# A change to a kernel

A Trainium2 kernel in raw Bass. Each change is traced through the code before it is run; then its result is given, and at the end why.

## The inputs

The reference program's inputs, by name, type and shape:

~~~text
x: float32 [8, 256, 256]
itok_BxS_0_999: int32 [8, 256]
itok_BxS_0_4: int32 [8, 256]
cond_512: float32 [8, 128]
cond_64: float32 [8, 64]
fside_Bx32_0: float32 [8, 32]
mask_BxS_ik0: int32 [8, 256]
L0_cond_pw_g: float32 [250, 256]
L0_cond_pw_b: float32 [250, 256]
L0_cond_cp_g: float32 [5, 256]
L0_cond_cp_b: float32 [5, 256]
L0_cond_tm_g: float32 [5, 256]
L0_cond_tm_b: float32 [5, 256]
L0_cond_ms_g: float32 [3, 256]
L0_cond_ms_b: float32 [3, 256]
L0_cond_mem_W1: float32 [128, 256]
L0_cond_mem_b1: float32 [256]
L0_cond_mem_W2: float32 [256, 256]
L0_cond_mem_b2: float32 [256]
L0_cond_mem_g: float32 [256]
L0_cond_mem_be: float32 [256]
L0_cond_noi_W1: float32 [64, 256]
L0_cond_noi_b1: float32 [256]
L0_cond_noi_W2: float32 [256, 256]
L0_cond_noi_b2: float32 [256]
L0_cond_noi_g: float32 [256]
L0_cond_noi_be: float32 [256]
L0_cond_res_W1: float32 [32, 256]
L0_cond_res_b1: float32 [256]
L0_cond_res_W2: float32 [256, 256]
L0_cond_res_b2: float32 [256]
L0_cond_res_g: float32 [256]
L0_cond_res_be: float32 [256]
L0_cond_int_W1: float32 [1536, 256]
L0_cond_int_b1: float32 [256]
L0_cond_int_W2: float32 [256, 256]
L0_cond_int_b2: float32 [256]
L0_cond_int_g: float32 [256]
L0_cond_int_be: float32 [256]
L0_cond_aw: float32 [6]
L0_attn_W_qkv: float32 [256, 768]
L0_attn_b_qkv: float32 [768]
L0_attn_W_proj: float32 [256, 256]
L0_attn_b_proj: float32 [256]
L0_cond2_k_aff_w: float32 [256, 128]
L0_cond2_k_aff_b: float32 [256]
L0_cond2_k_w: float32 [256, 256]
L0_cond2_k_b: float32 [256]
L0_cond2_o_aff_w: float32 [256, 128]
L0_cond2_o_aff_b: float32 [256]
L0_cond2_o_w: float32 [256, 256]
L0_cond2_o_b: float32 [256]
L0_ffn_Wqkv: float32 [6, 256, 3072]
L0_ffn_q_scale: float32 [6, 64]
L0_ffn_k_scale: float32 [6, 64]
L0_ffn_Wo: float32 [6, 1024, 256]
L0_ffn_ln_g: float32 [6, 256]
L0_ffn_ln_b: float32 [6, 256]
L0_ffn_W1: float32 [6, 256, 1364]
L0_ffn_b1: float32 [6, 1364]
L0_ffn_W2: float32 [6, 682, 256]
L0_ffn_b2: float32 [6, 256]
~~~

## The kernel

This version passes the check below. Parts that the changes do not touch are left out, as marked.

~~~python
from contextlib import ExitStack
import numpy as np
import concourse.bass as bass
import concourse.mybir as mybir
from concourse.alu_op_type import AluOpType as ALU
F32 = mybir.dt.float32
BF16 = mybir.dt.bfloat16
I32 = mybir.dt.int32
ACT = mybir.ActivationFunctionType
AX = mybir.AxisListType
P = 128
B, N, D = 8, 256, 256
NU = N // P
KT = D // P
LANES = ("pe", "act", "dve", "pool", "sp")
class Stretch:
    def __init__(self, nc, ctx, name, counts, steps):
        self.name, self.steps, self.new = name, steps, {}
        self.old = counts.get(name, {})
        self.eng = dict(zip(LANES, (nc.tensor, nc.scalar, nc.vector, nc.gpsimd, nc.sync)))
        self.carrier = ctx.enter_context(nc.semaphore(f"{name}_carrier"))
        self.sem = {lane: ctx.enter_context(nc.semaphore(f"{name}_{lane}")) for lane in LANES}
        self.per = {lane: self.old.get(("per", lane), 1) for lane in LANES}
        self.base, self.count, self.seen = {}, {}, {}
        if steps:
            for lane in LANES:
                self.eng[lane].sem_inc(self.sem[lane], self.per[lane])
    def begin(self, step=0):
        self.step, self.base, self.seen = step, {}, {}
        self.count = {lane: 0 for lane in LANES}
    def mark(self, lane, instruction, *name):
        self.count[lane] += 1
        assert name not in self.new or self.new[name] == (lane, self.count[lane]), name
        self.new[name] = (lane, self.count[lane])
        instruction.then_inc(self.sem[lane], 1)
        return instruction
    def wait(self, lane, *name, back=0):
        maker, at = self.old.get(name, ("pe", 1))
        at -= back * self.per[maker]
        if self.old and self.seen.get((lane, maker), -10**9) >= at:
# ... lines 41 to 48 stand in the diff
    def wait_unit(self, lane, name, unit, units):
        if unit < 0:
            if self.steps:
                self.wait(lane, name, unit + units, back=1)
        else:
            self.wait(lane, name, unit)
    def end(self):
        for lane in LANES:
            self.new["per", lane] = max(self.count[lane], 1)
        Stretch.made[self.name] = self.new
NH, HD = 16, 16
NTILE = 4
SLOT = 32
INT_IN = 6
FQ = NTILE * P
def conditioned_blocks(nc, ctx, counts, io, ident, eps_ln, state, resid):
    def sb(name, shape, dt=F32):
        return ctx.enter_context(nc.sbuf_tensor(name, shape, dt))
    banks = [ctx.enter_context(nc.psum_tensor(f"bank{k}", [P, 512], F32)) for k in range(8)]
    ids = sb("ids", [P, 3, NU * B], I32)
    w_int1 = sb("w_int1", [P, 2 * INT_IN, D])
    w_mix = sb("w_mix", [P, 8, D])
    w_int2 = sb("w_int2", [P, KT, D])
    w_qk = sb("w_qk", [P, KT, 2 * FQ])
    w_v = sb("w_v", [P, KT, D])
    w_proj = sb("w_proj", [P, KT, D])
    k_w, o_w = sb("k_w", [P, KT, D]), sb("o_w", [P, KT, D])
# ... lines 76 to 78 left out
    s_t = [sb(f"s_t{m}", [w, B]) for m, w in enumerate((128, 64, 32))]
    m_w1 = [sb(f"m_w1{m}", [w, D]) for m, w in enumerate((128, 64, 32))]
    m_w2 = [sb(f"m_w2{m}", [P, KT, D]) for m in range(3)]
    m_rows = sb("m_rows", [B, 3, 3, D])
# ... lines 83 to 88 left out
    m_hid = sb("m_hid", [P, KT, B])
    m_out, m_norm = sb("m_out", [B, D]), sb("m_norm", [B, D])
    m_stat, m_mv, m_sd, m_rs = sb("m_stat", [B, 6]), sb("m_mv", [B, 2]), sb("m_sd", [B, 1]), sb("m_rs", [B, 1])
    m_t = sb("m_t", [P, 3, KT, B])
    int_bias = sb("int_bias", [P, KT, B])
    style = sb("style", [P, 4, B])
    k_sq, o_sq = sb("k_sq", [P, KT, D]), sb("o_sq", [P, KT, D])
    eps_mod = sb("eps_mod", [P, 1])
    dma = ctx.enter_context(nc.semaphore("dma_front"))
    pre = Stretch(nc, ctx, "front_setup", counts, 0)
    body = Stretch(nc, ctx, "front", counts, B)
    pre.begin()
# ... lines 101 to 111 left out
    for dst, src, w in ((rows, "rows", P), (aw, "aw", P), (m_rows, "m_rows", B)):
        d = dst[:, :] if len(dst.shape) == 2 else dst.ap().rearrange(flat[len(dst.shape)])
        nc.scalar.dma_start(d, io[src].broadcast_to([w, io[src].shape[1]])).then_inc(dma, 16)
# ... lines 115 to 123 left out
    for lane in ("pe", "act", "dve", "pool"):
        pre.eng[lane].wait_ge(dma, n)
    pre.mark("dve", nc.vector.tensor_reduce(amax[:, :], aw[:, :], AX.X, ALU.max, negate=True), "amax")
    pre.wait("act", "amax")
    pre.mark("act", nc.scalar.activation(mix[:, :], aw[:, :], ACT.Exp, bias=amax[:, :], accum_out=esum[:, :]),
             "mix_exp")
    pre.wait("dve", "mix_exp")
    pre.mark("dve", nc.vector.reciprocal(erec[:, :], esum[:, :]), "erec")
    pre.wait("dve", "erec")
    pre.mark("dve", nc.vector.tensor_scalar(mix[:, :], mix[:, :], erec[:, 0:1], None, ALU.mult), "mix")
    pre.wait("dve", "mix")
    for dst, blk in ((0, 0), (2, 1), (6, 5)):
        nc.vector.tensor_scalar(w_mix[:, dst:dst + 2, :], w_int1[:, 2 * blk:2 * blk + 2, :],
                                mix[:, blk:blk + 1], None, ALU.mult)
    pre.mark("dve", nc.vector.tensor_scalar(w_mix[:, 4:6, :], w_int1[:, 4:6, :], mix[:, 2:3], None, ALU.mult),
             "w_mix", 2)
    for blk in (3, 4):
        pre.wait("dve", "w_mix", blk - 1)
        for kt in range(KT):
            m = nc.vector.scalar_tensor_tensor(out=w_mix[:, 4 + kt, :], in0=w_int1[:, 2 * blk + kt, :],
                                               scalar=mix[:, blk:blk + 1], in1=w_mix[:, 4 + kt, :],
                                               op0=ALU.mult, op1=ALU.add)
        pre.mark("dve", m, "w_mix", blk)
    for m3 in range(3):
        if m3:
            pre.wait("pe", "m_hid", m3 - 1)
        for mt in range(KT):
            m = nc.tensor.matmul(banks[0][:, mt * B:(mt + 1) * B], m_w1[m3][:, mt * P:(mt + 1) * P],
# ... lines 152 to 156 left out
        for mt in range(KT):
            m = nc.scalar.activation(m_hid[:, mt, :], banks[0][:, mt * B:(mt + 1) * B], ACT.Silu,
                                     bias=fcols[:, 2 * m3 + mt:2 * m3 + mt + 1])
# ... lines 160 to 163 left out
        for kt in range(KT):
            m = nc.tensor.matmul(banks[1][0:B, 0:D], m_hid[:, kt, :], m_w2[m3][:, kt, :],
# ... lines 166 to 168 left out
        pre.mark("dve", nc.vector.tensor_tensor(m_out[:, :], banks[1][0:B, 0:D], m_rows[:, m3, 0, :], ALU.add),
# ... lines 170 to 190 left out
        for kt in range(KT):
# ... lines 192 to 199 left out
    for mt in range(KT):
# ... lines 201 to 207 left out
    for mt in range(KT):
# ... lines 209 to 212 left out
        for mt in range(KT):
# ... lines 214 to 236 left out
    hid = sb("hid_t", [P, KT, N])
# ... lines 238 to 250 left out
    x1 = sb("x1_t", [P, KT, N])
# ... lines 252 to 259 left out
    dma_x = ctx.enter_context(nc.semaphore("dma_x"))
    dma_g = [ctx.enter_context(nc.semaphore(f"dma_g{k}")) for k in range(3)]
    def W(lane, *name, **kw):
        body.wait(lane, *name, **kw)
# ... lines 264 to 275 left out
        for kt in range(KT):
# ... lines 277 to 295 left out
    with nc.Fori(0, B) as b:
# ... lines 297 to 357 left out
        for mt in range(KT):
# ... lines 359 to 364 left out
        for mt in range(KT):
# ... lines 366 to 389 left out
        for half, (dst, nm) in enumerate(((q_t, "q"), (k_t, "k"))):
            for c in range(2):
# ... lines 392 to 406 left out
                for t2 in range(2):
                    t = 2 * c + t2
                    m = A.activation(dst[:, t, :], bank[:, t2 * N:(t2 + 1) * N], ACT.Identity,
                                     bias=fcols[:, 16 + half * NTILE + t:][:, 0:1])
# ... lines 411 to 427 left out
        for kt in range(KT):
# ... lines 429 to 460 left out
        def scores(i):
# ... lines 462 to 525 left out
        stages = (scores, softmax, flip_p, weigh)
# ... lines 527 to 544 left out
        for mt in range(KT):
# ... lines 546 to 553 left out
        for mt in range(KT):
# ... lines 555 to 598 left out
        for u in range(NU):
            kh = kx[:, u, :].rearrange("p (h d) -> p h d", d=HD)
            dve(VT(prod.ap(), kh.unsqueeze(2).broadcast_to([P, NH, NH, HD]),
                   kh.unsqueeze(1).broadcast_to([P, NH, NH, HD]), ALU.mult), "hp", u)
            dve(V.tensor_reduce(sc.ap(), prod.ap(), AX.X, ALU.add), "hs", u)
            dve(V.tensor_reduce(scm[:, :], sc.ap(), AX.X, ALU.max), "hm", u)
            dve(VT(sc.ap(), sc.ap(), scm[:, :].unsqueeze(2).broadcast_to([P, NH, NH]), ALU.subtract), "hd", u)
# ... lines 606 to 608 left out
            dve(V.tensor_reduce(scs[:, :], sc.ap(), AX.X, ALU.add), "hsum", u)
            dve(V.reciprocal(scr[:, :], scs[:, :]), "hrec", u)
            dve(VT(sc.ap(), sc.ap(), scr[:, :].unsqueeze(2).broadcast_to([P, NH, NH]), ALU.mult), "hw", u)
            kd = kx[:, u, :].rearrange("p (j d) -> p d j", d=HD)
            dve(VT(prod.ap(), sc.ap().unsqueeze(2).broadcast_to([P, NH, HD, NH]),
                   kd.unsqueeze(1).broadcast_to([P, NH, HD, NH]), ALU.mult), "hq", u)
            dve(V.tensor_reduce(o2[:, u, :].rearrange("p (h d) -> p h d", d=HD), prod.ap(), AX.X, ALU.add),
# ... lines 616 to 619 left out
        M("act", A.activation(o2_t.ap(), two(PB[1]), ACT.Copy), "o2_t")
        W("pe", "o2_t")
        W("pe", "o")
        for mt in range(KT):
            for kt in range(KT):
                m = E.matmul(banks[7][:, mt * N:(mt + 1) * N], w_m[:, 1, kt, T(mt)], o2_t[:, kt, :],
# ... lines 626 to 628 left out
        for mt in range(KT):
            m = A.activation(state[:, bass.ds(b, 1), mt * PAD + 1:(mt + 1) * PAD].rearrange("p o n -> p (o n)"),
                             banks[7][:, mt * N:(mt + 1) * N], ACT.Identity, bias=fcols[:, 14 + mt:15 + mt])
        M("act", m, "ostate")
        body.end()
    nc.all_engine_barrier()
def write_out(nc, ctx, counts, out, ident, state, resid):
    def sb(name, shape, dt=F32):
        return ctx.enter_context(nc.sbuf_tensor(name, shape, dt))
    total = sb("total", [P, 2, KT, N])
    rows_out = sb("rows_out", [P, 2, NU, D])
    bank = [ctx.enter_context(nc.psum_tensor(f"out_bank{k}", [P, 512], F32)) for k in range(2)]
    dma_o = [ctx.enter_context(nc.semaphore(f"dma_o{k}")) for k in range(2)]
    last = Stretch(nc, ctx, "write_out", counts, 0)
    last.begin()
    for b in range(B):
# ... lines 645 to 647 left out
        last.mark("dve", nc.vector.tensor_tensor(
            total[:, s, :, :], resid[:, b, :].rearrange("p (k n) -> p k n", k=KT),
            state[:, b, :].rearrange("p (k n) -> p k n", k=KT)[:, :, 1:PAD], ALU.add), "total", b)
# ... lines 651 to 653 left out
        for u in range(NU):
            for kt in range(KT):
                m = nc.tensor.transpose(bank[s][:, u * D + kt * P:][:, 0:P], total[:, s, kt, u * P:(u + 1) * P],
                                        ident[:, :])
# ... lines 658 to 661 left out
        last.mark("act", nc.scalar.activation(rows_out[:, s, :, :].rearrange("p u d -> p (u d)"), bank[s][:, :],
                                              ACT.Copy), "rows", b)
        last.wait("sp", "rows", b)
        nc.sync.dma_start(out[b:b + 1, :, :].rearrange("o (u p) d -> p (o u) d", p=P), rows_out[:, s, :, :]
                          ).then_inc(dma_o[s], 16)
    for s in range(2):
        nc.sync.wait_ge(dma_o[s], 16 * (B // 2))
    last.end()
DEPTH, HEADS, DH, WIN = 6, 16, 64, 64
INNER = HEADS * DH
DI = int(D * 4 * 2 / 3)
NJ = -(-DI // P)
GH = 4
NG = HEADS // GH
UNITS = NG * NU
GC = GH * DH
PAD = N + 1
VR = 6
QK_SCALE = 8.0
NCOL = 2 * KT + 2 * NJ + KT
def local_layers(nc, ctx, counts, io, state, ident, eps_ln):
    def sb(name, shape, dt=F32):
        return ctx.enter_context(nc.sbuf_tensor(name, shape, dt))
    w_qkv = [sb(f"w_qkv{k}", [P, KT, NG, 3 * GC]) for k in range(2)]
    w_o = [sb(f"w_o{k}", [P, INNER // P, D]) for k in range(2)]
    w_1 = [sb(f"w_1{k}", [P, KT, 2 * DI]) for k in range(2)]
    w_2 = [sb(f"w_2{k}", [P, NJ, D]) for k in range(2)]
    cols = [sb(f"cols{k}", [P, NCOL]) for k in range(2)]
    qk_gain = [sb(f"qk_gain{k}", [P, 2, DH]) for k in range(2)]
    rot_cos, rot_sin = sb("rot_cos", [P, NU, 2, DH]), sb("rot_sin", [P, NU, 2, DH])
    cos_t, sin_t = sb("cos_t", [P, NU, 2, DH]), sb("sin_t", [P, NU, 2, DH])
# ... lines 693 to 695 left out
    half = sb("half", [P, 2 * GH])
    xa = sb("xa", [P, KT * PAD])
    sq = sb("sq", [P, 2, 2 * GC])
    norm2 = sb("norm2", [P, 2, 2 * GH])
    rnorm = sb("rnorm", [P, 2, 2 * GH])
    by_cos, by_sin = sb("by_cos", [P, 2, 2 * GC]), sb("by_sin", [P, 2, 2 * GC])
    turned = sb("turned", [P, 2, 2 * GC])
    qk_t = sb("qk_t", [P, 4, 4, P])
    v_tok = sb("v_tok", [P, VR, GC])
    v_shift = sb("v_shift", [P, NG, GC])
    negmax = sb("negmax", [P, 2, GH])
    escale, ebias = sb("escale", [P, 2, GH]), sb("ebias", [P, 2, GH])
    prob = sb("prob", [P, 2, GH, P])
    rsum, rinv = sb("rsum", [P, 2, GH]), sb("rinv", [P, 2, GH])
    prob_t = sb("prob_t", [P, 2, GH, P])
    attn_t = sb("attn_t", [P, INNER // P, N])
    x1 = sb("x1", [P, KT * PAD])
    cent, cent2 = sb("cent", [P, KT, N]), sb("cent2", [P, KT, N])
    sdev = sb("sdev", [P, N])
    lin_in = sb("lin_in", [P, KT, N])
    gate = sb("gate", [P, 2, N])
    hidden = sb("hidden", [P, NJ, N])
    def ps(name):
        return ctx.enter_context(nc.psum_tensor(name, [P, 512], F32))
    ps_qk = [ps("ps_qk0"), ps("ps_qk1")]
    ps_v = ps("ps_v")
# ... lines 722 to 733 stand in the diff
        for dst, src in ((w_qkv[k], io["w_qkv"]), (w_o[k], io["w_o"]), (w_1[k], io["w_1"]),
                         (w_2[k], io["w_2"]), (cols[k], io["cols"])):
            shape = dst.shape
            flat = dst[:, :] if len(shape) == 2 else dst.ap().rearrange(
                "p a b -> p (a b)" if len(shape) == 3 else "p a b c -> p (a b c)")
            nc.sync.dma_start(flat, src[one, :, :].rearrange("l p n -> (l p) n")).then_inc(dma_w[k], 16)
        nc.sync.dma_start(qk_gain[k].ap().rearrange("p a b -> p (a b)"),
                          io["qk_gain"][one, :].broadcast_to([P, 2 * DH])).then_inc(dma_w[k], 16)
    ready.begin()
    for dst, src in ((rot_cos, io["rot_cos"]), (rot_sin, io["rot_sin"])):
        nc.sync.dma_start(dst.ap().rearrange("p a b c -> p (a b c)"), src).then_inc(dma_c, 16)
    nc.sync.dma_start(band.ap().rearrange("p a b -> p (a b)"), io["band"]).then_inc(dma_c, 16)
    nc.sync.wait_ge(dma_c, 48)
    load_layer(0, 0)
    load_layer(1, 1)
    ready.mark("pool", nc.gpsimd.memset(mean_w[:, :], 1.0 / D), "mean_w")
    ready.mark("pool", nc.gpsimd.memset(half[:, :], -0.5), "half")
    ready.mark("pool", nc.gpsimd.memset(x1[:, :], 0.0), "x1_zero")
    ready.mark("pool", nc.gpsimd.memset(xa[:, :], 0.0), "xa_zero")
    ready.mark("dve", nc.vector.tensor_copy(ident_bf[:, :], ident[:, :]), "ident_bf")
    ready.end()
    nc.all_engine_barrier()
    def U(u):
        return slice(u * P, (u + 1) * P)
    def heads(ap, n=2 * GH):
# ... lines 759 to 798 stand in the diff
            sn = sin_t[:, u, a, :].rearrange("p (t d) -> p t d", t=2).unsqueeze(1)
# ... lines 800 to 841 stand in the diff
                             skip_group_check=True)
        for h in range(GH):
            r, c = slice(DH * (h % 2), DH * (h % 2) + DH), h // 2
            q, kk, before = qk_t[r, i % 4, c, :], qk_t[r, i % 4, 2 + c, :], qk_t[r, (i - 1) % 4, 2 + c, :]
            o = half_bank(h % 2, i)[:, U(h // 2)]
            m = nc.tensor.matmul(o[:, 0:WIN], q, kk[:, 0:WIN], start=False, stop=True, skip_group_check=True)
            m = nc.tensor.matmul(o[WIN:P, WIN:P], q[:, WIN:P], kk[:, WIN:P], start=False, stop=True,
                                 skip_group_check=True)
# ... lines 850 to 907 stand in the diff
                m = nc.tensor.matmul(out, v_tok[:, i % VR, vh], pt, start=True, stop=True)
# ... lines 909 to 920 stand in the diff
        gain, shift = c[:, 0:KT], c[:, KT:2 * KT]
        b_a, b_g = c[:, 2 * KT:2 * KT + NJ], c[:, 2 * KT + NJ:2 * KT + 2 * NJ]
# ... lines 923 to 1066 stand in the diff
    ctx = ExitStack()
    with ctx:
        state = ctx.enter_context(nc.sbuf_tensor("state", [P, B, KT * PAD], F32))
        resid = ctx.enter_context(nc.sbuf_tensor("resid", [P, B, KT * N], F32))
        ident = ctx.enter_context(nc.sbuf_tensor("ident", [P, P], F32))
        eps_ln = ctx.enter_context(nc.sbuf_tensor("eps_ln", [P, 1], F32))
        begun = ctx.enter_context(nc.semaphore("begun"))
        nc.gpsimd.memset(ident[:, :], 0.0).then_inc(begun, 1)
        nc.gpsimd.memset(eps_ln[:, :], 1e-5).then_inc(begun, 1)
        nc.gpsimd.memset(state[:, :, :], 0.0).then_inc(begun, 1)
        nc.gpsimd.wait_ge(begun, 3)
        nc.gpsimd.affine_select(out=ident[:, :], in_=ident[:, :], compare_op=ALU.not_equal, fill=1.0, base=0,
                                pattern=[[-1, P]], channel_multiplier=1).then_inc(begun, 1)
        nc.gpsimd.wait_ge(begun, 4)
        nc.all_engine_barrier()
        Stretch.made = made
        with ExitStack() as part:
            conditioned_blocks(nc, part, counts, io, ident, eps_ln, state, resid)
        with ExitStack() as part:
            local_layers(nc, part, counts, io, state, ident, eps_ln)
        with ExitStack() as part:
            write_out(nc, part, counts, out, ident, state, resid)
    return made
def shape_tables():
    half = np.arange(0, DH, 2, dtype=np.float64)
    t = np.arange(N, dtype=np.float64)[:, None]
    freqs = t * (1.0 / 10000.0 ** (half / DH))[None, :]
    scale = ((half + 0.4 * DH) / (1.4 * DH))[None, :] ** ((t - N // 2) / (WIN // 2))
# ... lines 1095 to 1097 left out
    tile = lambda a: np.ascontiguousarray(a.reshape(NU, P, 2, DH).transpose(1, 0, 2, 3).reshape(P, -1),
# ... lines 1099 to 1103 left out
    first = valid & ~(~odd & upper)
    band = np.where(np.concatenate([first, valid], 1), 0.0, -1e30)
    return tile(c), tile(s), band
def lay_out(a):
# ... lines 1108 to 1117 left out
    x["ids"] = cc(ids.reshape(3, B * NU, P).transpose(2, 0, 1).reshape(P, -1))
# ... lines 1119 to 1135 left out
    for m, (k, s) in enumerate((("mem", "cond_512"), ("noi", "cond_64"), ("res", "fside_Bx32_0"))):
# ... lines 1137 to 1139 left out
    x["m_rows"] = np.concatenate([a[f"{c}{k}_{q}"] for k in ("mem", "noi", "res") for q in ("b2", "g", "be")])[None, :]
    L = DEPTH
    w = a[f + "Wqkv"].reshape(L, KT, P, 3, NG, GC).transpose(0, 2, 1, 4, 3, 5)
    x["w_qkv"] = cc(w.reshape(L, P, -1))
    x["w_o"] = cc(a[f + "Wo"].reshape(L, INNER // P, P, D).transpose(0, 2, 1, 3).reshape(L, P, -1))
    x["w_1"] = cc(a[f + "W1"].reshape(L, KT, P, 2 * DI).transpose(0, 2, 1, 3).reshape(L, P, -1))
    pad = np.zeros((L, NJ * P - DI, D), np.float32)
    x["w_2"] = cc(np.concatenate([a[f + "W2"], pad], 1).reshape(L, NJ, P, D).transpose(0, 2, 1, 3).reshape(L, P, -1))
    cols3 = lambda v: v.reshape(L, -1, P).transpose(0, 2, 1)
    padded = lambda v: np.concatenate([v, np.zeros((L, NJ * P - DI), np.float32)], 1)
    b1 = a[f + "b1"]
    x["cols"] = cc(np.concatenate([cols3(a[f + "ln_g"]), cols3(a[f + "ln_b"]), cols3(padded(b1[:, :DI])),
                                   cols3(padded(b1[:, DI:])), cols3(a[f + "b2"])], 2))
    x["qk_gain"] = np.concatenate([a[f + "q_scale"], a[f + "k_scale"]], 1)
    x["rot_cos"], x["rot_sin"], x["band"] = shape_tables()
    return x
def kernel(**inputs):
# ... lines 1157 to 1162 left out
    counts = {}
    for _ in range(2):
        nc = bacc.Bacc("TRN2", target_bir_lowering=False, num_devices=1)
        io = {k: nc.dram_tensor(f"in_{k}", v.shape, mybir.dt.from_np(v.dtype), kind="ExternalInput").ap()
              for k, v in arrays.items()}
        out = nc.dram_tensor("out", (B, N, D), F32, kind="ExternalOutput").ap()
        counts = build(nc, io, out, counts)
    r = run_bass_kernel_spmd(nc, [{f"in_{k}": v for k, v in arrays.items()}], core_ids=[0])
    return r.results[0]["out"]
~~~

## The check

Each version is built for the chip and then run in the instruction-level simulator with its race detector on. The run must end, and the outputs must be finite and agree with the reference within bounds. A version can fail by a data race, a semaphore race, a deadlock, NaN or inf, wrong values, a read of memory that it has not written, or a refusal by the build. The simulator fills memory that was never written with NaN and refuses most reads of bytes that still belong to an earlier tile.

## Change 1, to the kernel above

~~~diff
--- before.py
+++ after.py
@@ -41,8 +41,8 @@
             return
         self.seen[lane, maker] = at
         if (lane, maker) not in self.base:
-            self.base[lane, maker] = (self.eng[lane].snap((self.step + 1) * self.per[maker])
-                                      if self.steps else 0)
+            before = (self.step + 1) * self.per[maker] if self.steps else 0
+            self.base[lane, maker] = before if isinstance(before, int) else self.eng[lane].snap(before)
         self.eng[lane].wait_ge(self.sem[maker], self.base[lane, maker] + at)
     def carry(self, lane):
         self.eng[lane].sem_inc(self.carrier, 1)
@@ -722,12 +722,12 @@
     ps_t = ps("ps_t")
     ps_s = [ps("ps_s0"), ps("ps_s1")]
     ps_f = [ps("ps_f0"), ps("ps_f1")]
-    ps_av, ps_pt = ps_f
     dma_w = [ctx.enter_context(nc.semaphore(f"dma_w{k}")) for k in range(2)]
     dma_c = ctx.enter_context(nc.semaphore("dma_c"))
     ready = Stretch(nc, ctx, "layer_setup", counts, 0)
     sec = Stretch(nc, ctx, "layer", counts, DEPTH)
-    body = Stretch(nc, ctx, "layer_batch", counts, DEPTH * B)
+    attn = Stretch(nc, ctx, "attn", counts, DEPTH * B)
+    ffn = Stretch(nc, ctx, "ffn", counts, DEPTH * B)
     W_DMAS = 6
     def load_layer(k, layer):
         one = bass.ds(layer, 1)
@@ -759,40 +759,41 @@
         return ap.rearrange("p (h t d) -> p h t d", t=2, d=DH // 2)
     def project(i, k):
         g, u = divmod(i, NU)
-        body.wait_unit("pe", "qk_square", i - 2, UNITS)
-        body.wait_unit("pe", "qk_by_sin", i - 2, UNITS)
+        attn.wait_unit("pe", "qk_square", i - 2, UNITS)
+        attn.wait_unit("pe", "qk_by_sin", i - 2, UNITS)
         for kt in range(KT):
             lhs = xa[:, (1 if kt == 0 else PAD) + u * P:][:, 0:P]
             m = nc.tensor.matmul(ps_qk[i % 2][:, :], lhs, w_qkv[k][:, kt, g, 0:2 * GC],
                                  start=kt == 0, stop=kt == KT - 1)
-        body.mark("pe", m, "qk", i)
-        body.wait_unit("pe", "v_copied", i - 1, UNITS)
+        attn.mark("pe", m, "qk", i)
+        attn.wait_unit("pe", "v_copied", i - 1, UNITS)
+        attn.wait_unit("pe", "attn_t", max(i - 4, -1), UNITS)
         for kt in range(KT):
             lhs = xa[:, (1 if kt == 0 else PAD) + u * P:][:, 0:P]
             m = nc.tensor.matmul(ps_v[:, 0:GC], lhs, w_qkv[k][:, kt, g, 2 * GC:3 * GC],
                                  start=kt == 0, stop=kt == KT - 1)
-        body.mark("pe", m, "v", i)
+        attn.mark("pe", m, "v", i)
     def rotate(i, k):
         g, u = divmod(i, NU)
         s = i % 2
         qk = ps_qk[s]
-        body.wait("act", "qk", i)
-        body.wait_unit("act", "norm2", i - 2, UNITS)
-        body.mark("act", nc.scalar.activation(sq[:, s, :], qk[:, :], ACT.Square), "qk_square", i)
-        body.wait("act", "v", i)
-        body.wait_unit("act", "attn", i - VR, UNITS)
+        attn.wait("act", "qk", i)
+        attn.wait_unit("act", "norm2", i - 2, UNITS)
+        attn.mark("act", nc.scalar.activation(sq[:, s, :], qk[:, :], ACT.Square), "qk_square", i)
+        attn.wait("act", "v", i)
+        attn.wait_unit("act", "attn", i - VR, UNITS)
         m = nc.scalar.activation(v_tok[:, i % VR, :], ps_v[:, 0:GC], ACT.Copy)
         if u == 0:
-            body.wait_unit("act", "attn", i + 1 - UNITS, UNITS)
+            attn.wait_unit("act", "attn", i + 1 - UNITS, UNITS)
             m = nc.scalar.activation(v_shift[WIN:P, g, :], ps_v[WIN:P, 0:GC], ACT.Copy)
         else:
             m = nc.scalar.activation(v_shift[0:WIN, g, :], ps_v[0:WIN, 0:GC], ACT.Copy)
-        body.mark("act", m, "v_copied", i)
-        body.wait("dve", "qk_square", i)
-        body.wait_unit("dve", "turned", i - 2, UNITS)
+        attn.mark("act", m, "v_copied", i)
+        attn.wait("dve", "qk_square", i)
+        attn.wait_unit("dve", "turned", i - 2, UNITS)
         shape = [P, 2, GH, DH]
         cs = cos_t[:, u, :, :].unsqueeze(2).broadcast_to(shape)
-        body.mark("dve", nc.vector.tensor_tensor(
+        attn.mark("dve", nc.vector.tensor_tensor(
             by_cos[:, s, :].rearrange("p (a h d) -> p a h d", a=2, h=GH),
             qk[:, :].rearrange("p (a h d) -> p a h d", a=2, h=GH), cs, ALU.mult), "qk_by_cos", i)
         for a in range(2):
@@ -800,42 +801,43 @@
             cut = slice(a * GC, (a + 1) * GC)
             m = nc.vector.tensor_tensor(heads(by_sin[:, s, cut]), heads(qk[:, cut])[:, :, ::-1, :],
                                         sn.broadcast_to([P, GH, 2, DH // 2]), ALU.mult)
-        body.mark("dve", m, "qk_by_sin", i)
-        body.wait("dve", "qk_square", i)
-        body.wait_unit("dve", "rnorm", i - 2, UNITS)
-        body.mark("dve", nc.vector.tensor_reduce(norm2[:, s, :], sq[:, s, :].rearrange(
+        attn.mark("dve", m, "qk_by_sin", i)
+        attn.wait("dve", "qk_square", i)
+        attn.wait_unit("dve", "rnorm", i - 2, UNITS)
+        attn.mark("dve", nc.vector.tensor_reduce(norm2[:, s, :], sq[:, s, :].rearrange(
             "p (h d) -> p h d", d=DH), AX.X, ALU.add), "norm2", i)
-        body.wait("dve", "norm2", i)
-        body.mark("dve", nc.vector.tensor_scalar(norm2[:, s, :], norm2[:, s, :], 1e-24, None, ALU.max),
+        attn.wait("dve", "norm2", i)
+        attn.mark("dve", nc.vector.tensor_scalar(norm2[:, s, :], norm2[:, s, :], 1e-24, None, ALU.max),
                   "norm2_floor", i)
-        body.wait("pool", "norm2_floor", i)
-        body.wait_unit("pool", "ebias", i - 2, UNITS)
-        body.mark("pool", nc.gpsimd.tensor_tensor(rnorm[:, s, :], norm2[:, s, :], half[:, :], ALU.pow),
+        attn.wait("pool", "norm2_floor", i)
+        attn.wait_unit("pool", "ebias", i - 2, UNITS)
+        attn.mark("pool", nc.gpsimd.tensor_tensor(rnorm[:, s, :], norm2[:, s, :], half[:, :], ALU.pow),
                   "rnorm", i)
-        body.wait("pool", "qk_by_sin", i)
-        body.wait_unit("pool", "turned_t", i - 2, UNITS)
+        attn.wait("pool", "qk_by_sin", i)
+        attn.wait_unit("pool", "turned_t", i - 2, UNITS)
         m = nc.gpsimd.tensor_tensor(turned[:, s, :], by_cos[:, s, :], by_sin[:, s, :], ALU.add)
-        body.mark("pool", m, "turned", i)
-        body.wait("pool", "turned", i)
+        attn.mark("pool", m, "turned", i)
+        attn.wait("pool", "turned", i)
         kk = turned[:, s, GC:].rearrange("p (h d) -> p h d", d=DH)
         m = nc.gpsimd.tensor_tensor(kk, kk, rnorm[:, s, GH:].unsqueeze(2).broadcast_to([P, GH, DH]), ALU.mult)
-        body.mark("pool", m, "k_unit", i)
+        attn.mark("pool", m, "k_unit", i)
     def flip_qk(i):
-        body.wait("pe", "k_unit", i)
-        body.wait_unit("pe", "qk_t", i - 1, UNITS)
+        attn.wait("pe", "k_unit", i)
+        attn.wait_unit("pe", "qk_t", i - 1, UNITS)
+        attn.wait_unit("pe", "prob_t", max(i - 2, -1), UNITS)
         for c in range(4):
             m = nc.tensor.transpose(ps_t[:, U(c)], turned[:, i % 2, U(c)], ident[:, :])
-        body.mark("pe", m, "turned_t", i)
-        body.wait("act", "turned_t", i)
-        body.wait_unit("act", "scores", i - 3, UNITS)
-        body.mark("act", nc.scalar.activation(qk_t[:, i % 4, :, :].rearrange("p a b -> p (a b)"),
+        attn.mark("pe", m, "turned_t", i)
+        attn.wait("act", "turned_t", i)
+        attn.wait_unit("act", "scores", i - 3, UNITS)
+        attn.mark("act", nc.scalar.activation(qk_t[:, i % 4, :, :].rearrange("p a b -> p (a b)"),
                                               ps_t[:, :], ACT.Copy), "qk_t", i)
     def half_bank(odd, i):
         return ps_s[odd][:, 0:2 * P]
     def score(i):
         u, s = i % NU, i % 2
-        body.wait("pe", "qk_t", i)
-        body.wait_unit("pe", "prob", i - 1, UNITS)
+        attn.wait("pe", "qk_t", i)
+        attn.wait_unit("pe", "prob", i - 1, UNITS)
         for odd in range(2):
             nc.tensor.matmul(half_bank(odd, i).rearrange("p (h k) -> p h k", h=2), ident_bf[:, :],
                              band[:, u, :].unsqueeze(1).broadcast_to([P, 2, P]), start=True, stop=False,
@@ -850,58 +852,55 @@
             if u:
                 m = nc.tensor.matmul(o[0:WIN, WIN:P], q[:, 0:WIN], before[:, WIN:P], start=False, stop=True,
                                      skip_group_check=True)
-        body.mark("pe", m, "scores", i)
+        attn.mark("pe", m, "scores", i)
     def soften(i):
         s = i % 2
-        body.wait("dve", "scores", i)
-        body.wait_unit("dve", "ebias", i - 2, UNITS)
+        attn.wait("dve", "scores", i)
+        attn.wait_unit("dve", "ebias", i - 2, UNITS)
         for odd in range(2):
             m = nc.vector.tensor_reduce(negmax[:, s, odd::2], half_bank(odd, i).rearrange(
                 "p (h k) -> p h k", h=2), AX.X, ALU.max, negate=True)
-        body.mark("dve", m, "negmax", i)
-        body.wait("dve", "rnorm", i)
-        body.wait_unit("dve", "prob", i - 2, UNITS)
-        body.mark("dve", nc.vector.tensor_scalar(escale[:, s, :], rnorm[:, s, 0:GH], QK_SCALE, None, ALU.mult),
+        attn.mark("dve", m, "negmax", i)
+        attn.wait("dve", "rnorm", i)
+        attn.wait_unit("dve", "prob", i - 2, UNITS)
+        attn.mark("dve", nc.vector.tensor_scalar(escale[:, s, :], rnorm[:, s, 0:GH], QK_SCALE, None, ALU.mult),
                   "escale", i)
-        body.wait("dve", "escale", i)
-        body.wait("dve", "negmax", i)
-        body.mark("dve", nc.vector.tensor_tensor(ebias[:, s, :], negmax[:, s, :], escale[:, s, :], ALU.mult),
+        attn.wait("dve", "escale", i)
+        attn.wait("dve", "negmax", i)
+        attn.mark("dve", nc.vector.tensor_tensor(ebias[:, s, :], negmax[:, s, :], escale[:, s, :], ALU.mult),
                   "ebias", i)
-        body.wait("act", "ebias", i)
-        body.wait_unit("act", "prob_t_ps", i - 2, UNITS)
-        body.wait_unit("act", "rinv", i - 2, UNITS)
+        attn.wait("act", "ebias", i)
+        attn.wait_unit("act", "prob_t_ps", i - 2, UNITS)
+        attn.wait_unit("act", "rinv", i - 2, UNITS)
         for h in range(GH):
             m = nc.scalar.activation(prob[:, s, h, :], half_bank(h % 2, i)[:, U(h // 2)], ACT.Exp, bias=ebias[:, s, h:h + 1],
                                      scale=escale[:, s, h:h + 1], accum_out=rsum[:, s, h:h + 1])
-        body.mark("act", m, "prob", i)
-        body.wait("dve", "prob", i)
-        body.wait_unit("dve", "prob_unit", i - 2, UNITS)
-        body.mark("dve", nc.vector.reciprocal(rinv[:, s, :], rsum[:, s, :]), "rinv", i)
-        body.wait("dve", "rinv", i)
+        attn.mark("act", m, "prob", i)
+        attn.wait("dve", "prob", i)
+        attn.wait_unit("dve", "prob_unit", i - 2, UNITS)
+        attn.mark("dve", nc.vector.reciprocal(rinv[:, s, :], rsum[:, s, :]), "rinv", i)
+        attn.wait("dve", "rinv", i)
         for h in range(GH):
             m = nc.vector.tensor_scalar(prob[:, s, h, :], prob[:, s, h, :], rinv[:, s, h:h + 1], None, ALU.mult)
-        body.mark("dve", m, "prob_unit", i)
+        attn.mark("dve", m, "prob_unit", i)
     def flip_prob(i):
-        body.wait("pe", "prob_unit", i)
-        body.wait_unit("pe", "prob_t", i - 1, UNITS)
-        if i == 0:
-            body.wait("pe", "state", back=1)
+        attn.wait("pe", "prob_unit", i)
+        attn.wait_unit("pe", "prob_t", i - 1, UNITS)
+        attn.wait_unit("pe", "qk_t", min(i + 1, UNITS - 1), UNITS)
         for h in range(GH):
-            m = nc.tensor.transpose(ps_pt[:, U(h)], prob[:, i % 2, h, :], ident[:, :])
-        body.mark("pe", m, "prob_t_ps", i)
-        body.wait("dve", "prob_t_ps", i)
-        body.wait_unit("dve", "attn", i - 2, UNITS)
-        body.mark("dve", nc.vector.tensor_copy(prob_t[:, i % 2, :, :].rearrange("p a b -> p (a b)"),
-                                               ps_pt[:, :]), "prob_t", i)
+            m = nc.tensor.transpose(ps_t[:, U(h)], prob[:, i % 2, h, :], ident[:, :])
+        attn.mark("pe", m, "prob_t_ps", i)
+        attn.wait("dve", "prob_t_ps", i)
+        attn.wait_unit("dve", "attn", i - 2, UNITS)
+        attn.mark("dve", nc.vector.tensor_copy(prob_t[:, i % 2, :, :].rearrange("p a b -> p (a b)"),
+                                               ps_t[:, :]), "prob_t", i)
     def attend(i):
         g, u = divmod(i, NU)
-        body.wait("pe", "prob_t", i)
-        body.wait("pe", "v_copied", i)
-        body.wait_unit("pe", "attn_t", i - 1, UNITS)
-        if i == 0:
-            body.wait("pe", "state", back=1)
+        attn.wait("pe", "prob_t", i)
+        attn.wait("pe", "v_copied", min(i + 3, UNITS - 1))
+        attn.wait_unit("pe", "attn_t", i - 1, UNITS)
         for h in range(GH):
-            out = ps_av[DH * (h % 2):DH * (h % 2) + DH, P * (h // 2):P * (h // 2) + P]
+            out = ps_v[DH * (h % 2):DH * (h % 2) + DH, P * (h // 2):P * (h // 2) + P]
             vh = slice(h * DH, (h + 1) * DH)
             pt = prob_t[:, i % 2, h, :]
             if u == 0:
@@ -909,12 +908,12 @@
             else:
                 m = nc.tensor.matmul(out[:, 0:WIN], v_shift[:, g, vh], pt[:, 0:WIN], start=True, stop=True)
                 m = nc.tensor.matmul(out[:, WIN:P], v_tok[:, i % VR, vh], pt[:, WIN:P], start=True, stop=True)
-        body.mark("pe", m, "attn", i)
-        body.wait("act", "attn", i)
+        attn.mark("pe", m, "attn", i)
+        attn.wait("act", "attn", i)
         if i == 0:
-            body.wait("act", "w_o", back=1)
-        body.mark("act", nc.scalar.activation(
-            attn_t[:, 2 * g:2 * g + 2, U(u)], ps_av[:, 0:GC].rearrange("p (a b) -> p a b", a=2), ACT.Copy),
+            ffn.wait("act", "w_o")
+        attn.mark("act", nc.scalar.activation(
+            attn_t[:, 2 * g:2 * g + 2, U(u)], ps_v[:, 0:GC].rearrange("p (a b) -> p a b", a=2), ACT.Copy),
             "attn_t", i)
     def feed_forward(k, b):
         c = cols[k]
@@ -923,144 +922,176 @@
         b_2 = c[:, 2 * KT + 2 * NJ:]
         whole = lambda t: t[:, :].rearrange("p (k n) -> p k n", k=KT)[:, :, 1:PAD]
         shifted = lambda t: t[:, 1:1 + KT * N].rearrange("p (k n) -> p k n", k=KT)
-        body.wait("pe", "attn_t", UNITS - 1)
-        body.wait("pe", "state", back=1)
+        mine = state[:, bass.ds(b, 1), :].rearrange("p o n -> p (o n)")
+        attn.wait("pe", "attn_t", UNITS - 1, back=1)
+        ffn.wait("pe", "state", back=1)
         for mt in range(KT):
             for j in range(INNER // P):
                 m = nc.tensor.matmul(ps_f[0][:, mt * N:(mt + 1) * N], w_o[k][:, j, U(mt)], attn_t[:, j, :],
                                      start=j == 0, stop=j == INNER // P - 1)
-        body.mark("pe", m, "w_o")
-        body.wait("dve", "w_o")
-        body.wait("dve", "mean", back=1)
-        body.wait("dve", "state", back=1)
-        body.mark("dve", nc.vector.tensor_tensor(whole(x1), ps_f[0][:, :].rearrange("p (k n) -> p k n", k=KT),
-                                                 whole(xa), ALU.add), "x1")
-        body.wait("pe", "x1")
-        body.wait("pe", "gated", NJ - 1, back=1)
+        ffn.mark("pe", m, "w_o")
+        ffn.wait("dve", "w_o")
+        ffn.wait("dve", "mean", back=1)
+        ffn.wait("dve", "state", back=1)
+        ffn.mark("dve", nc.vector.tensor_tensor(whole(x1), ps_f[0][:, :].rearrange("p (k n) -> p k n", k=KT),
+                                                whole(mine), ALU.add), "x1")
+        yield
+        ffn.wait("pe", "x1")
+        ffn.wait("pe", "gated", NJ - 1, back=1)
         for kt in range(KT):
             m = nc.tensor.matmul(ps_f[1][:, 0:N], mean_w[:, :], shifted(x1)[:, kt, :],
                                  start=kt == 0, stop=kt == KT - 1)
-        body.mark("pe", m, "mean")
-        body.wait("dve", "mean")
-        body.wait("dve", "cent2", back=1)
-        body.mark("dve", nc.vector.tensor_tensor(cent[:, :, :], shifted(x1),
-                                                 ps_f[1][:, 0:N].unsqueeze(1).broadcast_to([P, KT, N]),
-                                                 ALU.subtract), "cent")
-        body.wait("act", "cent")
-        body.wait("act", "var", back=1)
-        body.mark("act", nc.scalar.activation(cent2[:, :, :], cent[:, :, :], ACT.Square), "cent2")
-        body.wait("pe", "cent2")
+        ffn.mark("pe", m, "mean")
+        ffn.wait("dve", "mean")
+        ffn.wait("dve", "cent2", back=1)
+        ffn.mark("dve", nc.vector.tensor_tensor(cent[:, :, :], shifted(x1),
+                                                ps_f[1][:, 0:N].unsqueeze(1).broadcast_to([P, KT, N]),
+                                                ALU.subtract), "cent")
+        ffn.wait("act", "cent")
+        ffn.wait("act", "var", back=1)
+        ffn.mark("act", nc.scalar.activation(cent2[:, :, :], cent[:, :, :], ACT.Square), "cent2")
+        yield
+        ffn.wait("pe", "cent2")
         for kt in range(KT):
             m = nc.tensor.matmul(ps_f[1][:, N:2 * N], mean_w[:, :], cent2[:, kt, :],
                                  start=kt == 0, stop=kt == KT - 1)
-        body.mark("pe", m, "var")
-        body.wait("act", "var")
-        body.wait("act", "normed", back=1)
-        body.mark("act", nc.scalar.activation(sdev[:, :], ps_f[1][:, N:2 * N], ACT.Sqrt, bias=eps_ln[:, :]),
-                  "sdev")
-        body.wait("dve", "sdev")
-        body.mark("dve", nc.vector.reciprocal(sdev[:, :], sdev[:, :]), "rdev")
-        body.wait("dve", "rdev")
-        body.mark("dve", nc.vector.tensor_tensor(cent[:, :, :], cent[:, :, :],
-                                                 sdev[:, :].unsqueeze(1).broadcast_to([P, KT, N]), ALU.mult),
-                  "normed")
-        body.wait("dve", "normed")
-        body.wait("dve", "hid", NJ - 1, back=1)
+        ffn.mark("pe", m, "var")
+        ffn.wait("act", "var")
+        ffn.wait("act", "normed", back=1)
+        ffn.mark("act", nc.scalar.activation(sdev[:, :], ps_f[1][:, N:2 * N], ACT.Sqrt, bias=eps_ln[:, :]),
+                 "sdev")
+        ffn.wait("dve", "sdev")
+        ffn.mark("dve", nc.vector.reciprocal(sdev[:, :], sdev[:, :]), "rdev")
+        ffn.wait("dve", "rdev")
+        ffn.mark("dve", nc.vector.tensor_tensor(cent[:, :, :], cent[:, :, :],
+                                                sdev[:, :].unsqueeze(1).broadcast_to([P, KT, N]), ALU.mult),
+                 "normed")
+        ffn.wait("dve", "normed")
+        ffn.wait("dve", "hid", NJ - 1, back=1)
         for kt in range(KT):
             m = nc.vector.tensor_scalar(lin_in[:, kt, :], cent[:, kt, :], gain[:, kt:kt + 1],
                                         shift[:, kt:kt + 1], ALU.mult, ALU.add)
-        body.mark("dve", m, "lin_in")
-        body.wait("pe", "lin_in")
-        for j in range(NJ):
-            w = min(P, DI - j * P)
-            f = ps_f[j % 2]
-            if j == 0:
-                body.wait("pe", "x1")
-            elif j == 1:
-                body.wait("pe", "sdev")
-            else:
-                body.wait("pe", "gated", j - 2)
-            for kt in range(KT):
-                m = nc.tensor.matmul(f[0:w, 0:N], w_1[k][:, kt, j * P:j * P + w], lin_in[:, kt, :],
-                                     start=kt == 0, stop=kt == KT - 1)
-            for kt in range(KT):
-                m = nc.tensor.matmul(f[0:w, N:2 * N], w_1[k][:, kt, DI + j * P:DI + j * P + w], lin_in[:, kt, :],
-                                     start=kt == 0, stop=kt == KT - 1)
-            body.mark("pe", m, "hid", j)
-            body.wait("act", "hid", j)
-            if j >= 2:
-                body.wait("act", "gated", j - 2)
-            else:
-                body.wait("act", "gated", j + NJ - 2, back=1)
-            body.mark("act", nc.scalar.activation(gate[0:w, j % 2, :], f[0:w, N:2 * N], ACT.Gelu,
-                                                  bias=b_g[0:w, j:j + 1]), "gate", j)
-            body.wait("dve", "gate", j)
-            if j == 0:
-                body.wait("dve", "out", back=1)
-            body.mark("dve", nc.vector.scalar_tensor_tensor(
-                out=hidden[0:w, j, :], in0=f[0:w, 0:N], scalar=b_a[0:w, j:j + 1], in1=gate[0:w, j % 2, :],
-                op0=ALU.add, op1=ALU.mult), "gated", j)
-        body.wait("pe", "gated", NJ - 1)
+        ffn.mark("dve", m, "lin_in")
+        yield
+        for j0 in range(0, NJ, 2):
+            for j in (j0, j0 + 1):
+                w = min(P, DI - j * P)
+                f = ps_f[j % 2]
+                ffn.wait("pe", "lin_in")
+                if j >= 2:
+                    ffn.wait("pe", "gated", j - 2)
+                for half, first in enumerate((j * P, DI + j * P)):
+                    for kt in range(KT):
+                        m = nc.tensor.matmul(f[0:w, half * N:(half + 1) * N], w_1[k][:, kt, first:first + w],
+                                             lin_in[:, kt, :], start=kt == 0, stop=kt == KT - 1)
+                ffn.mark("pe", m, "hid", j)
+            for j in (j0, j0 + 1):
+                w = min(P, DI - j * P)
+                ffn.wait("act", "hid", j)
+                if j >= 2:
+                    ffn.wait("act", "gated", j - 2)
+                else:
+                    ffn.wait("act", "gated", j + NJ - 2, back=1)
+                ffn.mark("act", nc.scalar.activation(gate[0:w, j % 2, :], ps_f[j % 2][0:w, N:2 * N], ACT.Gelu,
+                                                     bias=b_g[0:w, j:j + 1]), "gate", j)
+            for j in (j0, j0 + 1):
+                w = min(P, DI - j * P)
+                ffn.wait("dve", "gate", j)
+                if j == 0:
+                    ffn.wait("dve", "out", back=1)
+                ffn.mark("dve", nc.vector.scalar_tensor_tensor(
+                    out=hidden[0:w, j, :], in0=ps_f[j % 2][0:w, 0:N], scalar=b_a[0:w, j:j + 1],
+                    in1=gate[0:w, j % 2, :], op0=ALU.add, op1=ALU.mult), "gated", j)
+            yield
+        ffn.wait("pe", "gated", NJ - 1)
         for mt in range(KT):
             for j in range(NJ):
                 w = min(P, DI - j * P)
                 m = nc.tensor.matmul(ps_f[0][:, mt * N:(mt + 1) * N], w_2[k][0:w, j, U(mt)], hidden[0:w, j, :],
                                      start=j == 0, stop=j == NJ - 1)
-        body.mark("pe", m, "out")
-        body.wait("dve", "out")
+        ffn.mark("pe", m, "out")
+        ffn.wait("dve", "out")
         for mt in range(KT):
             m = nc.vector.scalar_tensor_tensor(
-                out=state[:, bass.ds(b, 1), mt * PAD + 1:(mt + 1) * PAD].rearrange("p o n -> p (o n)"),
+                out=mine[:, mt * PAD + 1:(mt + 1) * PAD],
                 in0=ps_f[0][:, mt * N:(mt + 1) * N], scalar=b_2[:, mt:mt + 1],
                 in1=whole(x1)[:, mt, :], op0=ALU.add, op1=ALU.add)
-        body.mark("dve", m, "state")
-    def one_batch(k, b, step):
-        body.begin(step)
-        body.wait("pool", "x1", back=1)
-        body.wait("pool", "v", UNITS - 1, back=1)
-        body.wait("pool", "state", back=1)
-        body.mark("pool", nc.gpsimd.tensor_copy(
+        ffn.mark("dve", m, "state")
+        yield
+    FF_STEPS = (1, 2, 3, 5, 7, 9, 10)
+    def attention(k, b):
+        attn.wait("pool", "v", UNITS - 1, back=1)
+        ffn.wait("pool", "state", back=1)
+        attn.carry("pool")
+        attn.mark("pool", nc.gpsimd.tensor_copy(
             xa[:, :], state[:, bass.ds(b, 1), :].rearrange("p o n -> p (o n)")), "xa")
-        body.wait("pe", "xa")
-        body.wait("dve", "xa")
-        stages = (lambda i: (project(i, k), rotate(i, k)), flip_qk, score_soften, flip_prob, attend)
+        attn.wait("pe", "xa")
+        stages = (lambda i: (project(i, k), rotate(i, k)), flip_qk, lambda i: (score(i), soften(i)),
+                  flip_prob, attend)
         for t in range(UNITS + len(stages) - 1):
             for s in reversed(range(len(stages))):
                 if 0 <= t - s < UNITS:
                     stages[s](t - s)
-        feed_forward(k, b)
-        body.end()
-    def score_soften(i):
-        score(i)
-        soften(i)
-    with nc.Fori(0, DEPTH // 2) as pair:
+            yield t
+    def tables(k, count):
+        for lane in ("pe", "act", "dve"):
+            sec.eng[lane].wait_ge(dma_w[k], count * (16 * W_DMAS))
+            sec.carry(lane)
+        attn.wait("dve", "qk_by_sin", UNITS - 1, back=1)
+        gb = qk_gain[k].ap().unsqueeze(1).broadcast_to([P, NU, 2, DH])
+        m = nc.vector.tensor_tensor(cos_t.ap(), rot_cos.ap(), gb, ALU.mult)
+        for a in range(2):
+            turn = qk_gain[k][:, a, :].rearrange("p (t d) -> p t d", t=2)[:, ::-1, :]
+            m = nc.vector.tensor_tensor(
+                sin_t[:, :, a, :].rearrange("p u (t d) -> p u t d", t=2),
+                rot_sin[:, :, a, :].rearrange("p u (t d) -> p u t d", t=2),
+                turn.unsqueeze(1).broadcast_to([P, NU, 2, DH // 2]), ALU.mult)
+        sec.mark("dve", m, "tables")
+        sec.wait("dve", "tables")
+        sec.carry("dve")
+    def both(step, k, b, k_next, b_next, weights=None):
+        attn.begin(step + 1)
+        ffn.begin(step)
+        if weights is not None:
+            sec.begin(weights[0])
+            tables(k_next, weights[1])
+            sec.end()
+        parts = feed_forward(k, b)
+        for t in attention(k_next, b_next):
+            if t in FF_STEPS:
+                next(parts)
+        attn.end()
+        ffn.end()
+    attn.begin(0)
+    ffn.begin(-1)
+    sec.begin(0)
+    tables(0, 1)
+    sec.end()
+    for _ in attention(0, 0):
+        pass
+    attn.end()
+    def layer_pair(pair, final):
         for k in range(2):
-            step = pair * 2 + k
-            sec.begin(step)
-            for lane in ("pe", "act", "dve"):
-                sec.eng[lane].wait_ge(dma_w[k], (pair + 1) * (16 * W_DMAS))
-            sec.carry("pe")
-            sec.carry("act")
-            nc.vector.wait_ge(body.sem["dve"], (pair * 2 + k) * (B * body.per["dve"]) + body.per["dve"])
-            gb = qk_gain[k].ap().unsqueeze(1).broadcast_to([P, NU, 2, DH])
-            m = nc.vector.tensor_tensor(cos_t.ap(), rot_cos.ap(), gb, ALU.mult)
-            for a in range(2):
-                turn = qk_gain[k][:, a, :].rearrange("p (t d) -> p t d", t=2)[:, ::-1, :]
-                m = nc.vector.tensor_tensor(
-                    sin_t[:, :, a, :].rearrange("p u (t d) -> p u t d", t=2),
-                    rot_sin[:, :, a, :].rearrange("p u (t d) -> p u t d", t=2),
-                    turn.unsqueeze(1).broadcast_to([P, NU, 2, DH // 2]), ALU.mult)
-            sec.mark("dve", m, "tables")
-            sec.wait("dve", "tables")
-            sec.carry("dve")
-            sec.end()
-            with nc.Fori(0, B) as b:
-                one_batch(k, b, pair * (2 * B) + (k * B + b))
-            for lane in ("pe", "act", "dve"):
-                nc.sync.wait_ge(body.sem[lane], (pair * 2 + k + 1) * (B * body.per[lane]) + body.per[lane])
-            sec.carry("sp")
-            with nc.sync.If(pair < DEPTH // 2 - 1):
-                load_layer(k, (pair * 2 + (k + 2)) % DEPTH)
+            first = pair * (2 * B) + k * B
+            with nc.Fori(0, B - 1) as b:
+                both(first + b, k, b, k, b + 1)
+            if final and k == 1:
+                attn.begin(first + B)
+                ffn.begin(first + B - 1)
+                for _ in feed_forward(k, B - 1):
+                    pass
+                ffn.end()
+                return
+            both(first + (B - 1), k, B - 1, 1 - k, 0, (pair * 2 + (k + 1), pair + (k + 1)))
+            if not final:
+                for lane in ("pe", "act", "dve"):
+                    for part, done in ((attn, first + (B + 1)), (ffn, first + B)):
+                        nc.sync.wait_ge(part.sem[lane], (done) * part.per[lane] + part.per[lane])
+                sec.carry("sp")
+                load_layer(k, pair * 2 + (k + 2))
+    with nc.Fori(0, DEPTH // 2 - 1) as pair:
+        layer_pair(pair, False)
+    layer_pair(DEPTH // 2 - 1, True)
     nc.all_engine_barrier()
 def build(nc, io, out, counts):
     made = {}
~~~

### Trace

1. The hunks in order.
- `Stretch.wait`: an integer base is no longer put through `snap`.
- Allocation: the aliases `ps_av, ps_pt = ps_f` go. One `body` becomes two semaphore sets, `attn` and `ffn`.
- `project`, `flip_qk`, `flip_prob`, `attend`: attention output moves to `ps_v`, flipped probabilities to `ps_t`, with new waits on both banks.
- `feed_forward`: becomes a generator, reads the residual from `state` instead of `xa`, and regroups the `j` loop in pairs.
- Driver: attention of step s+1 is interleaved with feed-forward of step s. `tables`, weight loads, the prologue and the final layer are rearranged.

2. Semaphore arithmetic. Each set starts at `per`, and a wait needs `(step + 1) * per + at`, less `per` for `back=1`. Attention step 0 with `back=1` needs `at <= per`, which the initial increment meets. The prologue has `ffn.begin(-1)`, so the base is 0. There `ffn.wait("act", "w_o")` needs 1, and `state` with `back=1` needs per − per = 0, as state is the last DVE mark. Both hold at once. Each set is re-traced several times with the same marks in the same order, so the assertion in `mark` holds. The last `attn.begin(48)` makes no mark and has no `end`, so the recorded counts stay.

3. Is `ps_v` safe with two uses? UNITS = 4·2 = 8, and at tick t the stages run reversed: `attend(t-4)`, `flip_prob(t-3)`, score, `flip_qk(t-1)`, `project(t)`.
- `attend(0)` at t=4 follows `project(3)`; it waits `v_copied` of min(3, 7) = 3.
- `project(4)` then waits `attn_t` 0.
- `attend(5)` to `attend(7)` wait `v_copied` 7 and the previous `attn_t`.
- `project(0)` to `project(3)` ask for unit −1, meaning `attn_t` 7 of the previous step.
Every writer waits for the ScalarE read of the previous contents, so the bank's users alternate cleanly.

4. `ps_t` likewise. `flip_prob(0)` at t=3 follows `flip_qk(1)` at t=2 and waits `qk_t` 1. `flip_qk(2)` at t=3 comes after `flip_prob(0)` and waits `prob_t` 0. `flip_prob(6)` and `flip_prob(7)` wait `qk_t` 7. `flip_qk(0)` and `flip_qk(1)` wait the previous step's `prob_t` 7. The ScalarE and VectorE reads are separated by a TensorE write ordered after each. The Trainium skill's PSUM page makes two engines on one bank and quadrant an error; these waits keep them apart.

5. Removing the serial feed-forward might expose cross-step slots. `v_tok` has VR=6 for 8 units: new unit 0 takes slot 0, last used by old unit 6, but `wait_unit("act", "attn", i - VR)` names only old unit 2. Is unit 6 still being read? ScalarE first waits `v` 0 of the new step. That matmul follows old `attend(6)` and `attend(7)` on TensorE, and the TensorE page says matmuls start and complete in program order; besides, `project(0)` waits old `attn_t` 7. The slot is free. `qk_t` has four slots and 8 is a multiple, so `scores` 5 of the old step covers slot 0. The two-slot buffers use i−2 with 8 even.

6. `attn_t` is shared by the two parts. Feed-forward s waits `attn_t` 7 with `back=1` while attn stands at s+1, hence step s. `attend(0)` of s+1 on ScalarE waits `w_o` of ffn step s before overwriting; later attends follow on that queue. `w_o` is issued at t=1, `attend(0)` at t=4, so this wait looks backward in issue order.

7. `xa` and `state`. Residual reads now use `mine`, so the dropped `x1` wait before the `xa` copy has no reader left to guard; `project` is the sole reader and `v` 7 is awaited. The copy for step s+1 reads `state[b+1]`, or `state[0]` of the next layer, written seven ffn steps before s; the wait covers step s−1. VectorE meanwhile writes `state[b]`, a different batch. Its own earlier copy out of `state[b]` precedes `attn_t` 7, which `w_o` awaited.

8. Feed-forward removals: the `x1` wait for j=0 and the `sdev` wait for j=1. PE now waits `lin_in`, marked on VectorE after `x1` and after VectorE waited `sdev`, so both bank reads are ordered. In the pairs, hid j waits `gated` j−2, and `gated` follows `gate`, covering both column halves. `gate` slots 0 and 1 wait old gated 4 and 5. DI=682, NJ=6, so pairs end at 5 with width 42. Bank 0 for `out` is released through gated 5; next `w_o` waits `state`. The local `half` hides the tensor only inside this function.

9. Yield count: x1, cent2, lin_in, three pairs, final, making seven. `FF_STEPS` has seven entries, all within ticks 0 to 11. Nothing is left unissued.

10. Weights. `tables(0, 1)` waits 96. In pair 0, k=0 ends with `tables(1, 1)`, then loads layer 2 into slot 0; k=1 ends with `tables(0, 2)`, needing 192 from that load, already issued. Pair 1 loads layers 4 and 5; the final pair loads none. Before a load, SP waits attn step first+B and ffn step first+B−1 on three lanes, so all readers of slot k and the earlier DMA waiters are past. `cos_t` and `sin_t` are rewritten only after old `qk_by_sin` 7, and `sec.wait` orders the reads. sec steps run 0 to 5, consistent with the initial 1 plus one per table.

11. Is there a waiting cycle? Every wait checked names an instruction issued earlier in the traced order, on queues taken in that order, so none can close a cycle. Banks stay at 2+1+1+2+2 = 8, and SBUF is unchanged. More snapped bases live per engine (attn, ffn, sec); nothing printed gives a limit that they exceed.

12. Forecast. The riskiest new access is attention output in `ps_v` beside the v projection. `attn.wait("pe", "v_copied", min(i + 3, UNITS - 1))` and the `attn_t` wait in `project` close it. No fault was found; register pressure and the race detector's view of transitive ordering remain as residual risk. A pass is expected.

Verdict before the run: it passes the check (chance of passing: 84 in 100).

### Result

The version passed the check.

## Why change 1 passed

A near version failed with a data race:

~~~text
PsumBankConflict: PSUM bank conflict (core 0): Activation READ(ps_v) and the earlier PE WRITE(ps_v) both use PSUM bank 2, partitions 0-31, and nothing orders them: the earlier instruction is PE instruction #2238 and engine Activation is only synchronized with PE instructions through #2234.
Prior Instruction I-2373 :  PE Matmult out=[dt.float32@ps_v_set:[[512, 128], [1, 256]]] in=[dt.float32@w_qkv0_set+3584:[[6144, 128], [1, 256]], dt.float32@xa_set+257:[[514, 128], [1, 128]]] start_tensor_calc=False stop_tensor_calc=True tile_size=(128, 128) tile_position=(0, 0)  update:S[attn_pe]++1
[cut]
~~~

From that version to this one:

~~~diff
--- before.py
+++ after.py
@@ -768,5 +768,5 @@
         attn.mark("pe", m, "qk", i)
         attn.wait_unit("pe", "v_copied", i - 1, UNITS)
-        attn.wait_unit("pe", "attn_t", i - 4, UNITS)
+        attn.wait_unit("pe", "attn_t", max(i - 4, -1), UNITS)
         for kt in range(KT):
             lhs = xa[:, (1 if kt == 0 else PAD) + u * P:][:, 0:P]
@@ -825,5 +825,5 @@
         attn.wait("pe", "k_unit", i)
         attn.wait_unit("pe", "qk_t", i - 1, UNITS)
-        attn.wait_unit("pe", "prob_t", i - 2, UNITS)
+        attn.wait_unit("pe", "prob_t", max(i - 2, -1), UNITS)
         for c in range(4):
             m = nc.tensor.transpose(ps_t[:, U(c)], turned[:, i % 2, U(c)], ident[:, :])
@@ -1023,4 +1023,5 @@
         attn.wait("pool", "v", UNITS - 1, back=1)
         ffn.wait("pool", "state", back=1)
+        attn.carry("pool")
         attn.mark("pool", nc.gpsimd.tensor_copy(
             xa[:, :], state[:, bass.ds(b, 1), :].rearrange("p o n -> p (o n)")), "xa")
~~~

The place most easily broken is the step boundary of `ps_v`, which now serves both the v projection and the attention output. `project(0)` of a new step may run while ScalarE still copies the old step's `attend(7)` output into `attn_t`. In the code, `wait_unit` turns a negative unit into `unit + units` of the previous step. With `max(i - 4, -1)`, `project(0)` to `project(3)` all ask for `attn_t` 7, the bank's last reader.

The near version passed `i - 4`, so `project(0)` asked only for old `attn_t` 4. `attend(7)` had itself waited for `attn_t` 6, which leaves only the read of `attn_t` 7 open. Its message fits. The PE write has `w_qkv0_set+3584` and `xa_set+257`: `kt` 1, `g` 0, `u` 0, the v columns, so the last v matmul of `project(0)`. Activation was synchronized through #2234, and `project(0)` issues two qk and two v matmuls, which gives #2238. The message does not name the reading instruction; it is likely the `attn_t` copy of unit 7.

The rule is the message's: two engines on one PSUM bank with nothing ordering them. The PSUM page of the Trainium skill calls such a collision a hardware error. A simulator pass settles nothing about the chip.

The trace in hindsight. Step 3 decided it: "`project(0)` to `project(3)` ask for unit −1, meaning `attn_t` 7 of the previous step", the very wait whose weaker form raced.

Step 2 did not list `attn.carry("pool")`, whose body is printed as one `sem_inc`, but the claims it made stand. Step 12 left register pressure and transitive ordering in the race detector open; the build and run of this version settle both for this checker. The chip remains not run.

To carry over. When a PSUM bank gains a second use inside a software-pipelined loop, check the first trips of each step: where nothing else orders the writer after the bank's last reader in the previous step, a wait with a wrapped negative unit must cover that reader, not only the unit a fixed distance back.
